# A change to a kernel

A Trainium2 kernel in raw Bass. Each change is traced through the code before it is run; then its result is given, and at the end why.

## The inputs

From the reference program:

~~~python
kernel_name = 'mk_metaformer_d1_conv_nhwc128_d72e9c'
~~~

The reference program's inputs, by name, type and shape:

~~~text
x: float32 [4, 128, 128, 128]
L0_conv_A_kernel: float32 [128, 7, 7]
L0_conv_B_kernel: float32 [128, 7, 7]
L0_conv_gate_A_kernel: float32 [128, 7, 7]
L0_conv_gate_B_kernel: float32 [128, 7, 7]
L0_conv_W_out: float32 [128, 128]
L0_conv_b_out: float32 [128]
L0_ffn_router_w: float32 [128, 8]
L0_ffn_router_b: float32 [8]
L0_ffn_expert_w: float32 [8, 128, 128]
L0_ffn_expert_b: float32 [8, 128]
~~~

## The kernel

This version passes the check below. Parts that the changes do not touch are left out, as marked.

~~~python
import concourse.bass as bass
from concourse import mybir
from contextlib import ExitStack
def metaformer_layer(nc, x, A_kernel, B_kernel, gate_A_kernel, gate_B_kernel, W_out, b_out,
                     router_w, router_b, expert_w, expert_b, out):
    f32, f16, bf16 = mybir.dt.float32, mybir.dt.float16, mybir.dt.bfloat16
    i32, u32 = mybir.dt.int32, mybir.dt.uint32
    ALU = mybir.AluOpType
    ACT = mybir.ActivationFunctionType
    AX = mybir.AxisListType.X
    NB, H, W, C = x.shape
    E = router_w.shape[1]
    KS = A_kernel.shape[1]
    RAD = KS // 2
    STEPS = 8
    PAIR = 2
    PAIRS = NB // PAIR
    R = 4
    QI = H // R
    Q = PAIR * QI
    HP = H + 2 * RAD
    NT = 2 * KS * 2
    SPAN = 16
    DIAG = 2 * (SPAN - 1 + RAD) + 1
    MID = SPAN - 1 + RAD
    GRP = 2
    KSC = 256.0
    EPS_SCAN, EPS1, EPS2 = 1e-6, 1e-6, 1e-5
    F0 = 1.0 - 2.0 ** -STEPS
    CW = 2 * KS - 1
    CR = NB * CW
    HALF = E // 2
    LN_EXP_SET = 6
    DVE_LN = 2
    def dve_rows(k):
        return R - 1 if k % 2 == 0 else R
# ... lines 37 to 39 left out
    with ctx:
        def sb(name, shape, dt):
            return ctx.enter_context(nc.sbuf_tensor(name, shape, dt))
        def pb(name, shape, dt):
            return ctx.enter_context(nc.psum_tensor(name, shape, dt))
        def sem(name):
            return ctx.enter_context(nc.semaphore(name))
        XN = sb("XN", [128, C, PAIR * HP, 2], f16)
# ... lines 48 to 73 left out
        NSC = 5
        GB, BB, EW, RW, EB = range(NSC)
# ... lines 76 to 78 left out
        KAP, IKAP, NSG, SBV, ISE, SR, SEB, KWE = range(8)
# ... lines 80 to 100 left out
        def ytmp(n):
            return ys[:, n * 512:(n + 1) * 512].rearrange("p (s n) -> p s n", s=2)
# ... lines 103 to 105 left out
        def tmp(n):
            used[0] += n
            return xnf[:, used[0] - n:used[0]]
# ... lines 109 to 133 left out
        NCV = 3
# ... lines 135 to 137 left out
        PT = pb("PT", [128, R, W], f32)
        PX = pb("PX", [128, R, W], f32)
        PW = pb("PW", [128, R, C], f32)
        PM = pb("PM", [128, 512], f32)
        PY = [pb(f"PY{i}", [128, 512], f32) for i in range(4)]
        PR = PM[:, 0:R * E]
        PWT = PM[0:96, 256:256 + 64].bitcast(f16)
        tbl = nc.dram_tensor("circulant_table", [C, DIAG, NT], f16).ap()
        fixed = nc.dram_tensor("corner_rows", [CR, KS, C], f32).ap()
# ... lines 147 to 198 left out
        lg_ready = sem("lg_ready")
# ... lines 200 to 212 left out
        wTs_ready = sem("wTs_ready")
# ... lines 214 to 223 left out
        block = ctx.enter_context(nc.Block())
        def loop(eng, a, b, step, body, peel=False):
            if peel or b - a <= step:
                for k in range(min(step, b - a)):
                    body(a, k)
                a += step
            if a >= b:
                return
            assert (b - a) % step == 0
            with eng.Fori(0, (b - a) // step, 1) as turn:
                for k in range(step):
                    body(turn * step + a, k)
        def wait_pos(eng, s, value, at_least_one):
            if at_least_one:
                eng.wait_ge(s, value)
        NW_IN = 4 + 3 + 12 + 1 + 1
        PARTS = ((0, CW // 2, H - CW // 2), (CW // 2, CW - CW // 2, 0))
        @block.sync
        def _(sp):
# ... lines 243 to 272 left out
            for pair in range(PAIRS):
                n0, m0 = pair * Q, pair * C
                def ln_load(q, k):
                    if not (pair == 0 and isinstance(q, int) and q + k < 4):
                        sp.wait_ge(ln_hi, q + (n0 + k - 3))
                    sp.dma_start(xin[:, k % 4], xt[:, bass.ds((q + (n0 + k)) * R, R), :])\
                      .then_inc(x_in[k % 4], 16)
# ... lines 280 to 287 left out
                    def band(p0, w0, w1, wrap=0):
                        v0, v1 = W - w1, W - w0
                        diag = v0 + p0 - (W - 1) + wrap
                        src = bass.AP(tensor=tbl.tensor, offset=(c + g) * (DIAG * NT) + (MID + diag) * NT,
                                      ap=[[NT, SPAN], [DIAG * NT, GRP], [1, (v1 - v0) * NT]])
                        dst = circ[p0:p0 + SPAN, slot:slot + GRP, v0:v1, :].rearrange("p c w n -> p c (w n)")
                        sp.dma_start(dst, src).then_inc(circ_in[k], 16)
# ... lines 295 to 303 left out
                def x2_load(q, k, first, last):
# ... lines 305 to 322 left out
                    sp.dma_start(xin[W - RAD:W, slot, r0:r1],
                                 fixed[f0:f0 + r1 - r0, 0:RAD].rearrange("r w c -> w r c"))\
                      .then_inc(x2_in[slot], 16)
                def ahead(q, k, first=False, last=False):
                    sp.wait_ge(acc_ready, q + (n0 + k + 1))
                    x2_load(q, k + 4, first, last)
                def store(q, k):
                    n = q + (n0 + k)
                    sp.wait_ge(out_ready, n + 1)
                    sp.dma_start(ot[:, bass.ds(n * R, R), :], outs[:, k % 2]).then_inc(out_sent[k % 2], 16)
                def both(q, k):
                    ahead(q, k)
                    store(q, k)
# ... lines 336 to 339 left out
                for q in range(QI - 8, QI):
                    ahead(0, q, q + 4 == QI, q + 4 == QI - 1)
                    store(0, q)
                loop(sp, QI, Q - 8, 4, both)
                for q in range(Q - 8, Q):
                    if q + 4 < Q:
                        ahead(0, q, False, q + 4 == Q - 1)
                    store(0, q)
            for k in range(2):
                sp.wait_ge(out_sent[k], 16 * PAIRS * Q // 2)
        @block.gpsimd
        def _(g):
# ... lines 352 to 374 left out
            for pair in range(PAIRS):
                n0, m0 = pair * Q, pair * C
                def ln_root(q, k):
                    n = q + (n0 + k)
                    g.wait_ge(ln_aggr, n + 1)
                    g.tensor_tensor(ve[:, k % 2], mv[:, k % 2, :, 1], epst[:, 0], ALU.add)\
                     .then_inc(ln_ve, 1)
                    g.wait_ge(ln_ve, n + 1)
                    g.tensor_tensor(rstd[:, k % 2], ve[:, k % 2], mhalf[:, 0:R], ALU.pow).then_inc(ln_rstd, 1)
                def ln_low(q, k):
                    n = q + (n0 + k)
                    g.wait_ge(ln_hi, n + 1)
                    at = (q + k) * R + ((q + k) // QI) * (2 * RAD) + RAD
                    view = XN[:, :, bass.ds(at, R), :]
                    g.tensor_tensor(view[:, :, :, 1], xc[:, k % 2].rearrange("p r c -> p c r"),
                                    view[:, :, :, 0], ALU.subtract).then_inc(ln_lo, 1)
                def ln_both(q, k):
                    ln_root(q, k + 1)
                    ln_low(q, k)
                if pair:
                    g.wait_ge(xc2_ready, n0)
                ln_root(0, 0)
                loop(g, 0, Q - 2, 2, ln_both)
                ln_both(0, Q - 2)
                ln_low(0, Q - 1)
# ... lines 400 to 404 left out
                def h_low(c, k):
                    m = c + (m0 + k)
                    g.wait_ge(h_hi, m + 1)
                    view = XN[:, bass.ds(c + k, 1), :, :].rearrange("p o (b r) l -> p (o b) r l", b=PAIR)
                    g.tensor_tensor(view[:, :, RAD:RAD + H, 1],
                                    t_hp[:, k % 2].rearrange("p (b r) -> p b r", b=PAIR),
                                    view[:, :, RAD:RAD + H, 0], ALU.subtract).then_inc(h_lo, 1)
                loop(g, 0, C, 2, h_low)
                def root2(q, k):
                    n = q + (n0 + k)
                    g.wait_ge(ag2, n + 1)
                    g.tensor_tensor(ve[:, k % 2], mv[:, k % 2, :, 1], epst[:, 1], ALU.add)\
                     .then_inc(ve2, 1)
                    g.wait_ge(ve2, n + 1)
                    g.tensor_tensor(rstd[:, k % 2], ve[:, k % 2], mhalf[:, 0:R], ALU.pow).then_inc(rstd2, 1)
                def spread(q, k):
                    n = q + (n0 + k)
                    s = k % 2
                    g.wait_ge(w2_ready, n + 1)
                    g.tensor_tensor(wt1[:, :, :], oh1[:, :, :],
                                    w1[:, :].unsqueeze(2).broadcast_to([128, R, E]), ALU.mult).then_inc(wt_ready, 1)
                    g.tensor_tensor(wt2[:, :, :], oh2[:, :, :],
                                    w2[:, :].unsqueeze(2).broadcast_to([128, R, E]), ALU.mult).then_inc(wt_ready, 1)
                    g.wait_ge(wt_ready, 2 * n + 2)
                    wait_pos(g, acc_ready, n - 1, not (isinstance(q, int) and n < 2))
                    g.tensor_tensor(wsel[:, s], wt1[:, :, :], wt2[:, :, :], ALU.add).then_inc(w_ready, 1)
                def spread_low(q, k):
                    n = q + (n0 + k)
                    g.wait_ge(wh_ready, n + 1)
                    g.tensor_tensor(wcat[:, 1], wscl[:, :], wcat[:, 0], ALU.subtract).then_inc(wcat_ready, 1)
                def sum_row(q, k, r):
                    n = q + (n0 + k)
                    yr = ys[:, r * 512:(r + 2) * 512] if r >= dve_rows(k) else ys[:, r * 512:(r + 1) * 512]
                    g.wait_ge(act_part, n * R + r + 1)
                    if r >= dve_rows(k):
                        g.tensor_tensor(yr[:, 0:512], yr[:, 0:512], yr[:, 512:1024], ALU.add).then_inc(sum_8, 1)
                        count = n // 2 if isinstance(n, int) else (q + n0) // 2 + k // 2
                        g.wait_ge(sum_8, count + 1)
                    g.tensor_tensor(yr[:, 0:256], yr[:, 0:256], yr[:, 256:512], ALU.add).then_inc(sum_a, 1)
                    g.wait_ge(sum_a, n * R + r + 1)
                    wait_pos(g, out_ready, n, not (isinstance(q, int) and n < 1))
                    g.tensor_tensor(ysum[:, r], yr[:, 0:128], yr[:, 128:256], ALU.add).then_inc(sum_b, 1)
                def final(q, k):
                    n = q + (n0 + k)
                    g.wait_ge(sum_b, R * n + R)
                    g.wait_ge(acc_ready, n + 1)
                    g.tensor_tensor(outs[:, k % 2], acc[:, k % 2], ysum[:, :, :], ALU.add).then_inc(out_ready, 1)
                def step(t, k, a2, a1, a0):
                    if a2:
                        root2(t, k + 2)
                    if a0:
                        sum_row(t, k, 0)
                        sum_row(t, k, 1)
                        sum_row(t, k, 2)
                    if a1:
                        spread(t, k + 1)
                    if a0:
                        sum_row(t, k, 3)
                    if a1:
                        spread_low(t, k + 1)
                    if a0:
                        final(t, k)
                step(0, -2, True, False, False)
                step(0, -1, True, True, False)
                loop(g, 0, Q - 4, 4, lambda t, k: step(t, k, True, True, True),
                     pair == 0)
                for k in range(Q - 4, Q):
                    step(0, k, k + 2 < Q, k + 1 < Q, True)
        @block.scalar
        def _(a):
            a.add_instruction(mybir.InstLoadActFuncSet(
                name=nc.get_next_instruction_name(), act_func_set_id=LN_EXP_SET, ins=[], outs=[],
                engine=mybir.EngineType.Activation))
            def corner(src, dst, func, **kw):
                a.activation(dst, src, func, **kw).then_inc(setup_a, 1)
            a.wait_ge(setup_p, P_CXT)
            corner(PT[:, :, :].rearrange("p r w -> p (r w)")[:, 0:7 * CR],
                   cxT[:, 0:7].rearrange("p w r -> p (w r)"), ACT.Copy)
            corner(PX[:, :, :].rearrange("p r w -> p (r w)")[:, 0:6 * CR],
                   cxT[:, 7:13].rearrange("p w r -> p (w r)"), ACT.Copy)
            flat = [ccv[:, k].rearrange("p w r -> p (w r)") for k in range(NCV)]
            a.wait_ge(setup_v, S_CCONV)
            corner(flat[0], ctm[0], ACT.Exp, scale=-1.0)
# ... lines 488 to 495 left out
            for pair in range(PAIRS):
                n0, m0 = pair * Q, pair * C
                def ln_high(q, k):
                    n = q + (n0 + k)
                    a.wait_ge(nmr_ready, n + 1)
                    wait_pos(a, ln_lo, n - 1, not (isinstance(q, int) and n < 2))
                    for r in range(DVE_LN, R):
                        ins = a.activation(xc[:, k % 2, r], xin[:, k % 4, r], ACT.Identity,
# ... lines 504 to 508 left out
                    a.activation(XN[:, :, bass.ds(at, R), 0], xc[:, k % 2].rearrange("p r c -> p c r"),
                                 ACT.Copy).then_inc(ln_hi, 1)
                loop(a, 0, Q, 4, ln_high, pair == 0)
                def gate(c, k):
                    m = c + (m0 + k)
                    a.wait_ge(conv_done, m + 1)
                    wait_pos(a, gate_rec, m - 1, not (isinstance(c, int) and m < 2))
                    a.activation(t_eg[:, k % 2], PY[k % 4][:, 0:256], ACT.Exp,
                                 scale=sc[:, NSG:NSG + 1]).then_inc(gate_exp, 1)
                def softplus_log(c, k):
                    m = c + (m0 + k)
                    s = k % 2
                    a.wait_ge(val, m + 1)
                    wait_pos(a, h_sum, m - 1, not (isinstance(c, int) and m < 2))
                    a.activation(t_l[:, s], t_v[:, s], ACT.Abs).then_inc(absv, 1)
                    a.wait_ge(absv, m + 1)
                    a.activation(t_l[:, s], t_l[:, s], ACT.Exp, scale=-1.0).then_inc(expn, 1)
                    a.wait_ge(expn, m + 1)
                    a.activation(t_l[:, s], t_l[:, s], ACT.Ln, bias=1.0).then_inc(logp, 1)
                def conv_end(c, k):
                    gate(c, k + 1)
                    softplus_log(c, k)
                gate(0, 0)
                loop(a, 0, C - 4, 4, conv_end, pair == 0)
                for k in range(C - 4, C - 1):
                    conv_end(0, k)
                softplus_log(0, C - 1)
                def h_copy(q, k):
                    n = q + (n0 + k)
                    a.wait_ge(t1_done, n + 1)
                    wait_pos(a, wout_done, n, not (isinstance(q, int) and n < 1))
                    a.activation(hT[:, :, :], PT[:, :, :], ACT.Copy).then_inc(hT_ready, 1)
                def x_high(q, k):
                    n = q + (n0 + k)
                    a.wait_ge(t2_done, n + 1)
                    wait_pos(a, moe_done, (n - 1) * R, not (isinstance(q, int) and n < 2))
                    a.activation(xTh[:, k % 2], PX[:, :, :], ACT.Copy).then_inc(xTh_ready, 1)
                def w_copy(q, k):
                    n = q + (n0 + k)
                    a.wait_ge(wT_done, n + 1)
                    wait_pos(a, pb_done, n, not (isinstance(q, int) and n < 1))
                    a.activation(wTs[:, :], PWT, ACT.Copy).then_inc(wTs_ready, 1)
                def weigh(q, k, r):
                    n = q + (n0 + k)
                    a.wait_ge(moe_done, n * R + r + 1)
                    a.wait_ge(w_ready, n + 1)
                    wait_pos(a, sum_b, (n - 1) * R + r + 1, not (isinstance(q, int) and n < 1))
                    halves = (1, 0) if r >= dve_rows(k) else (1,)
                    for place, s in enumerate(halves):
                        for e in range(HALF):
                            at = r * 512 + (place * HALF + e) * C
                            ins = a.activation(ys[:, at:at + C], PY[2 * (r % 2) + s][:, e * C:(e + 1) * C],
                                               ACT.Copy, scale=wsel[:, k % 2, r, s * HALF + e:s * HALF + e + 1])
                    ins.then_inc(act_part, 1)
                def normalise(q, k):
                    n = q + (n0 + k)
                    a.wait_ge(nmr2, n + 1)
                    wait_pos(a, t2_done, n - 1, not (isinstance(q, int) and n < 2))
                    for r in range(R):
                        ins = a.activation(xc[:, k % 2, r], x1[:, k % 4, r], ACT.Identity,
                                           scale=rstd[:, k % 2, r:r + 1], bias=nmr[:, k % 2, r:r + 1])
                    ins.then_inc(xc2_ready, 1)
                def w_parts(q, k):
                    n = q + (n0 + k)
                    a.wait_ge(w_ready, n + 1)
                    wait_pos(a, wT_done, n, not (isinstance(q, int) and n < 1))
                    a.activation(wscl[:, :], wsel[:, k % 2].rearrange("p r e -> p (r e)"), ACT.Copy,
                                 scale=sc[:, KWE:KWE + 1]).then_inc(wscl_ready, 1)
                    a.wait_ge(wscl_ready, n + 1)
                    a.activation(wcat[:, 0:3:2], wscl[:, :].unsqueeze(1).broadcast_to([128, 2, R * E]),
                                 ACT.Copy).then_inc(wh_ready, 1)
                def gap_exp(q, k):
                    n = q + (n0 + k)
                    a.wait_ge(gap_ready, n + 1)
                    a.activation(eg2[:, :], gap[:, :], ACT.Exp).then_inc(e_ready, 1)
                def step(t, k, a2, a1, a0):
                    if a2:
                        h_copy(t, k + 2)
                    if a0:
                        weigh(t, k, 0)
                        w_copy(t, k)
                    if a1:
                        x_high(t, k + 1)
                    if a0:
                        weigh(t, k, 1)
                    if a2:
                        normalise(t, k + 2)
                    if a0:
                        weigh(t, k, 2)
                    if a1:
                        gap_exp(t, k + 1)
                    if a0:
                        weigh(t, k, 3)
                    if a1:
                        w_parts(t, k + 1)
                step(0, -2, True, False, False)
                step(0, -1, True, True, False)
                loop(a, 0, Q - 4, 4, lambda t, k: step(t, k, True, True, True),
                     pair == 0)
                for k in range(Q - 4, Q):
                    step(0, k, k + 2 < Q, k + 1 < Q, True)
        @block.vector
        def _(v):
            done = [0]
            def setup(ins):
                done[0] += 1
                ins.then_inc(setup_v, 1)
                v.wait_ge(setup_v, done[0])
            def after(name):
                assert done[0] == SETUP[name], (name, done[0])
            v.wait_ge(weights_in, 16 * NW_IN)
            v.wait_ge(consts, 4)
            v.wait_ge(zeroed, 4)
            for col, src in ((GB, kraw[:, 0]), (BB, kraw[:, 1])):
                setup(v.tensor_reduce(w_abs[:, col:col + 1], src.rearrange("p i j -> p (i j)"), AX, ALU.max,
                                      apply_absolute_value=True))
# ... lines 625 to 639 left out
            def scale(dst, src, *ops):
                (o1, v1), (o2, v2) = ops if len(ops) == 2 else (ops[0], (None, None))
                if o2 is None:
                    setup(v.tensor_scalar(sc[:, dst:dst + 1], src, v1, None, o1))
                else:
                    setup(v.tensor_scalar(sc[:, dst:dst + 1], src, v1, v2, o1, o2))
            WS = 1.0 / KSC
# ... lines 647 to 698 left out
            L = CR - 2 * RAD
# ... lines 700 to 750 left out
            for pair in range(PAIRS):
                n0, m0 = pair * Q, pair * C
                def ln_stat(q, k):
                    n = q + (n0 + k)
                    nd = n // 4 if isinstance(n, int) else (q + n0) // 4 + k // 4
                    v.wait_ge(x_in[k % 4], nd * 16 + 16)
                    for r in range(R):
                        ins = v.bn_stats(stats[:, k % 2, r], xin[:, k % 4, r])
                    ins.then_inc(ln_stats, 1)
                def ln_moments(q, k):
                    for r in range(R):
                        ins = v.bn_aggr(mv[:, k % 2, r], stats[:, k % 2, r])
                    ins.then_inc(ln_aggr, 1)
                def ln_apply(q, k):
                    n = q + (n0 + k)
                    v.wait_ge(ln_rstd, n + 1)
                    wait_pos(v, ln_lo, n - 1, not (isinstance(q, int) and n < 2))
                    v.scalar_tensor_tensor(out=nmr[:, k % 2], in0=mv[:, k % 2, :, 0], scalar=-1.0,
                                           in1=rstd[:, k % 2], op0=ALU.mult, op1=ALU.mult)\
                     .then_inc(nmr_ready, 1)
                    for r in range(DVE_LN):
                        ins = v.tensor_scalar(xc[:, k % 2, r], xin[:, k % 4, r], mv[:, k % 2, r, 0:1],
                                              rstd[:, k % 2, r:r + 1], ALU.subtract, ALU.mult)
                    ins.then_inc(ln_xc, 1)
                def ln_both(q, k):
                    ln_stat(q, k + 1)
                    v.wait_ge(ln_stats, q + (n0 + k + 2))
                    ln_apply(q, k)
                    ln_moments(q, k + 1)
# ... lines 780 to 790 left out
                def value(c, k):
# ... lines 792 to 797 left out
                    v.wait_ge(gate_rec, m + 1)
                    wait_pos(v, absv, m - 1, not (isinstance(c, int) and m < 2))
                    v.scalar_tensor_tensor(out=t_v[:, s], in0=PY[k % 4][:, 256:512], scalar=sc[:, SBV:SBV + 1],
                                           in1=t_rs[:, s], op0=ALU.mult, op1=ALU.mult).then_inc(val, 1)
# ... lines 802 to 804 left out
                def finish(c, k):
                    m = c + (m0 + k)
                    s = k % 2
                    v.wait_ge(logp, m + 1)
                    v.wait_ge(relu, m + 1)
                    wait_pos(v, h_lo, m - 1, not (isinstance(c, int) and m < 2))
                    v.scalar_tensor_tensor(out=t_hp[:, s], in0=t_l[:, s], scalar=sc[:, KAP:KAP + 1],
                                           in1=t_relu[:, s], op0=ALU.mult, op1=ALU.add).then_inc(h_sum, 1)
                    v.wait_ge(h_sum, m + 1)
                    view = XN[:, bass.ds(c + k, 1), :, :].rearrange("p o (b r) l -> p (o b) r l", b=PAIR)
                    v.tensor_copy(view[:, :, RAD:RAD + H, 0],
                                  t_hp[:, s].rearrange("p (b r) -> p b r", b=PAIR)).then_inc(h_hi, 1)
                def conv_end(c, k):
                    value(c, k + 1)
                    finish(c, k)
                value(0, 0)
                loop(v, 0, C - 4, 4, conv_end, pair == 0)
                for k in range(C - 4, C - 1):
                    conv_end(0, k)
                finish(0, C - 1)
                def residual(q, k):
                    n = q + (n0 + k)
                    nd = n // 4 if isinstance(n, int) else (q + n0) // 4 + k // 4
                    v.wait_ge(wout_done, n + 1)
                    v.wait_ge(x2_in[k % 4], nd * 16 + 16)
                    v.scalar_tensor_tensor(out=x1[:, k % 4], in0=PW[:, :, :], scalar=sc[:, IKAP:IKAP + 1],
                                           in1=xin[:, k % 4], op0=ALU.mult, op1=ALU.add).then_inc(x1_ready, 1)
                def stat(q, k, r):
                    if r == 0:
                        v.wait_ge(x1_ready, q + (n0 + k + 1))
                    ins = v.bn_stats(stats[:, k % 2, r], x1[:, k % 4, r])
                    if r == R - 1:
                        ins.then_inc(st2, 1)
                def moments(q, k):
                    for r in range(R):
                        ins = v.bn_aggr(mv[:, k % 2, r], stats[:, k % 2, r])
                    ins.then_inc(ag2, 1)
                def mean_root(q, k):
                    n = q + (n0 + k)
                    v.wait_ge(rstd2, n + 1)
                    wait_pos(v, xc2_ready, n - 1, not (isinstance(q, int) and n < 2))
                    v.scalar_tensor_tensor(out=nmr[:, k % 2], in0=mv[:, k % 2, :, 0], scalar=-1.0,
                                           in1=rstd[:, k % 2], op0=ALU.mult, op1=ALU.mult).then_inc(nmr2, 1)
                def x_low(q, k):
                    n = q + (n0 + k)
                    v.wait_ge(xTh_ready, n + 1)
                    v.tensor_tensor(xTl[:, k % 2], PX[:, :, :], xTh[:, k % 2], ALU.subtract)\
                     .then_inc(xTl_ready, 1)
                def route(q, k):
                    n = q + (n0 + k)
                    v.wait_ge(router_done, n + 1)
                    v.scalar_tensor_tensor(out=lg[:, :, :].rearrange("p r e -> p (r e)"), in0=PR,
                                           scalar=sc[:, SR:SR + 1],
                                           in1=rb4[:, :, :].rearrange("p r e -> p (r e)"),
                                           op0=ALU.mult, op1=ALU.add).then_inc(lg_ready, 1)
                def largest(q, k):
                    for r in range(R):
                        ins = v.max(mx[:, r], lg[:, r])
                    ins.then_inc(mx_ready, 1)
                def places(q, k):
                    n = q + (n0 + k)
                    v.wait_ge(mx_ready, n + 1)
                    v.tensor_tensor(gap[:, :], mx[:, :, 1], mx[:, :, 0], ALU.subtract).then_inc(gap_ready, 1)
                    for r in range(R):
                        ins = v.max_index(mi[:, r], mx[:, r], lg[:, r])
                    ins.then_inc(mi_ready, 1)
                def one_hot(q, k):
                    n = q + (n0 + k)
                    v.wait_ge(mi_ready, n + 1)
                    wait_pos(v, wt_ready, 2 * n, not (isinstance(q, int) and n < 1))
                    for o, j in ((oh1, 0), (oh2, 1)):
                        ins = v.tensor_tensor(o[:, :, :], iota8[:, :, :],
                                              mi[:, :, j:j + 1].broadcast_to([128, R, E]), ALU.is_equal)
                    ins.then_inc(oh_ready, 1)
                def denominator(q, k):
                    n = q + (n0 + k)
                    v.wait_ge(e_ready, n + 1)
                    v.tensor_scalar(wden[:, :], eg2[:, :], 1.0, sc[:, ISE:ISE + 1], ALU.add, ALU.mult)\
                     .then_inc(wden_ready, 1)
                def first_share(q, k):
                    v.wait_ge(wden_ready, q + (n0 + k + 1))
                    v.reciprocal(w1[:, :], wden[:, :]).then_inc(w1_ready, 1)
                def second_share(q, k):
                    v.wait_ge(w1_ready, q + (n0 + k + 1))
                    v.tensor_tensor(w2[:, :], eg2[:, :], w1[:, :], ALU.mult).then_inc(w2_ready, 1)
                def weigh(q, k, r, e):
                    n = q + (n0 + k)
                    if r >= dve_rows(k):
                        return
                    pair_sum = (dve_rows(0) + dve_rows(1)) * HALF
                    before = (q + (n0 + k - k % 2)) * (pair_sum // 2) \
                        + (dve_rows(0) * HALF if k % 2 else 0)
                    if e == 0:
                        v.wait_ge(moe_done, n * R + r + 1)
                        v.wait_ge(w_ready, n + 1)
                        if r == 0 and not (isinstance(q, int) and n < 2):
                            v.wait_ge(out_sent[k % 2], (n // 2 if isinstance(n, int)
                                                        else (q + n0) // 2 + k // 2) * 16)
                    else:
                        v.wait_ge(dve_part, before + (r * HALF + e))
                    py = PY[2 * (r % 2)]
                    v.scalar_tensor_tensor(out=acc[:, k % 2, r], in0=py[:, e * C:(e + 1) * C],
                                           scalar=wsel[:, k % 2, r, e:e + 1],
                                           in1=acc[:, k % 2, r] if e else x1[:, k % 4, r],
                                           op0=ALU.mult, op1=ALU.add).then_inc(dve_part, 1)
                def bias(q, k):
                    n = q + (n0 + k)
                    rows = dve_rows(k)
                    v.wait_ge(pb_done, n + 1)
                    if rows < R:
                        v.scalar_tensor_tensor(out=acc[:, k % 2, rows:R], in0=PW[:, rows:R],
                                               scalar=sc[:, SEB:SEB + 1], in1=x1[:, k % 4, rows:R],
                                               op0=ALU.mult, op1=ALU.add)
                    pair_sum = (dve_rows(0) + dve_rows(1)) * HALF
                    before = (q + (n0 + k - k % 2)) * (pair_sum // 2)
                    v.wait_ge(dve_part, before + (pair_sum if k % 2 else dve_rows(0) * HALF))
                    v.scalar_tensor_tensor(out=acc[:, k % 2, 0:rows], in0=PW[:, 0:rows],
                                           scalar=sc[:, SEB:SEB + 1], in1=acc[:, k % 2, 0:rows],
                                           op0=ALU.mult, op1=ALU.add).then_inc(acc_ready, 1)
                def step(t, k, a2, a1, a0):
                    if a2:
                        residual(t, k + 2)
                    if a0:
                        weigh(t, k, 0, 0)
                    if a2:
                        stat(t, k + 2, 0)
                    if a0:
                        weigh(t, k, 0, 1)
                    if a2:
                        stat(t, k + 2, 1)
                    if a0:
                        weigh(t, k, 0, 2)
                    if a2:
                        stat(t, k + 2, 2)
                    if a0:
                        weigh(t, k, 0, 3)
                    if a2:
                        stat(t, k + 2, 3)
                    if a1:
                        x_low(t, k + 1)
                    if a2:
                        v.wait_ge(st2, t + (n0 + k + 3))
                    if a0:
                        weigh(t, k, 1, 0)
                    if a2:
                        moments(t, k + 2)
                    if a0:
                        weigh(t, k, 1, 1)
                        weigh(t, k, 1, 2)
                    if a2:
                        mean_root(t, k + 2)
                    if a0:
                        weigh(t, k, 1, 3)
                    if a1:
                        route(t, k + 1)
                        v.wait_ge(lg_ready, t + (n0 + k + 2))
                    if a0:
                        weigh(t, k, 2, 0)
                    if a1:
                        largest(t, k + 1)
                    if a0:
                        weigh(t, k, 2, 1)
                    if a1:
                        places(t, k + 1)
                    if a0:
                        weigh(t, k, 2, 2)
                    if a1:
                        one_hot(t, k + 1)
                    if a0:
                        weigh(t, k, 2, 3)
                        weigh(t, k, 3, 0)
                    if a1:
                        denominator(t, k + 1)
                    if a0:
                        weigh(t, k, 3, 1)
                    if a1:
                        first_share(t, k + 1)
                    if a0:
                        weigh(t, k, 3, 2)
                    if a1:
                        second_share(t, k + 1)
                    if a0:
                        weigh(t, k, 3, 3)
                        bias(t, k)
                step(0, -2, True, False, False)
                step(0, -1, True, True, False)
                loop(v, 0, Q - 4, 4, lambda t, k: step(t, k, True, True, True),
                     pair == 0)
                for k in range(Q - 4, Q):
                    step(0, k, k + 2 < Q, k + 1 < Q, True)
        @block.tensor
        def _(p):
            p.wait_ge(consts, 4)
            p.wait_ge(setup_v, S_ABS)
            p.transpose(PM[0:NSC, 0:128], w_abs, identf[:, :]).then_inc(setup_p, 1)
            p.wait_ge(setup_v, S_DIAG)
            p.matmul(PM[:, 128:128 + NSC], onesf[0:NSC, :], diag5[0:NSC], start=True, stop=True)\
             .then_inc(setup_p, 1)
            p.wait_ge(setup_v, S_DIAG + 1)
            p.matmul(PM[0:1, 256:256 + C], onesf[:, 0:1], w_raw, start=True, stop=True).then_inc(setup_p, 1)
            p.wait_ge(setup_v, S_CXN)
            for w in range(CW):
                bank, at = (PT, w) if w < 7 else (PX, w - 7)
                ins = p.transpose(bank[:, :, :].rearrange("p r w -> p (r w)")[:, at * CR:(at + 1) * CR],
                                  cxn[0:CR, w], identf[0:CR, 0:CR])
# ... lines 1010 to 1016 left out
            for pair in range(PAIRS):
                n0, m0 = pair * Q, pair * C
                def conv(c, k):
                    m = c + (m0 + k)
                    cg = (c + m0) // 4
                    p.wait_ge(circ_in[(k % 4) // GRP], (cg + (k // 4 + 1)) * (16 * 10))
                    wait_pos(p, val, m - 3, not (isinstance(c, int) and m < 4))
                    view = XN[:, bass.ds(c + k, 1), :, :].rearrange("p o (b r) l -> p (o b) r l", b=PAIR)
                    for cv in range(2):
                        into = PY[k % 4][:, cv * 256:(cv + 1) * 256].rearrange("p (b r) -> p b r", b=PAIR)
                        for i in range(KS):
                            for part, (wl, xl) in enumerate(((0, 0), (0, 1), (1, 0))):
                                ins = p.matmul(into, circ[:, k % 4, :, (cv * KS + i) * 2 + wl],
                                               view[:, :, 2 * RAD - i:2 * RAD - i + H, xl],
                                               start=(i == 0 and part == 0), stop=(i == KS - 1 and part == 2))
                    ins.then_inc(conv_done, 1)
                p.wait_ge(halo, 2 * PAIR * (pair + 1))
                if pair == 0:
                    p.wait_ge(setup_v, S_CFIX)
                else:
                    p.wait_ge(act_part, n0 * R)
                    p.wait_ge(dve_part, n0 // 2 * (dve_rows(0) + dve_rows(1)) * HALF)
                loop(p, 0, C, 4, conv, pair == 0)
                def turn_h(q, k):
                    n = q + (n0 + k)
                    wait_pos(p, hT_ready, n, not (isinstance(q, int) and n < 1))
                    at = (q + k) * R + ((q + k) // QI) * (2 * RAD) + RAD
                    for r in range(R):
                        for part in range(2):
                            src = XN[:, :, bass.ds(at + r, 1), part].rearrange("p c o -> p (c o)")
                            ins = p.matmul(PT[:, r], src, mirror[:, :], start=part == 0, stop=part == 1)
                    ins.then_inc(t1_done, 1)
                def project(q, k):
                    n = q + (n0 + k)
                    p.wait_ge(hT_ready, n + 1)
                    wait_pos(p, x1_ready, n, not (isinstance(q, int) and n < 1))
                    wait_pos(p, acc_ready, n - 2, not (isinstance(q, int) and n < 3))
                    for r in range(R):
                        p.matmul(PW[:, r], ones3[:, :], brow[:, :], start=True, stop=False)
                        ins = p.matmul(PW[:, r], hT[:, r], wf[:, :], start=False, stop=True)
                    ins.then_inc(wout_done, 1)
                def turn_x(q, k):
                    n = q + (n0 + k)
                    p.wait_ge(xc2_ready, n + 1)
                    wait_pos(p, xTl_ready, n, not (isinstance(q, int) and n < 1))
                    for r in range(R):
                        ins = p.transpose(PX[:, r], xc[:, k % 2, r], identf[:, :])
                    ins.then_inc(t2_done, 1)
                def router(q, k):
                    n = q + (n0 + k)
                    p.wait_ge(xTl_ready, n + 1)
                    wait_pos(p, wTs_ready, n, not (isinstance(q, int) and n < 1))
                    for r in range(R):
                        into = PR[:, r * E:(r + 1) * E]
                        p.matmul(into, xTh[:, k % 2, r], rwh[:, :], start=True, stop=False)
                        p.matmul(into, xTh[:, k % 2, r], rwl[:, :], start=False, stop=False)
                        ins = p.matmul(into, xTl[:, k % 2, r], rwh[:, :], start=False, stop=True)
                    ins.then_inc(router_done, 1)
                def turn_w(q, k):
                    n = q + (n0 + k)
                    p.wait_ge(wcat_ready, n + 1)
                    p.transpose(PWT, wcat[:, :, :].rearrange("p k e -> p (k e)"), ident[:, :]).then_inc(wT_done, 1)
                def bias(q, k, ahead):
                    n = q + (n0 + k)
                    p.wait_ge(wTs_ready, n + 1)
                    p.wait_ge(x1_ready, n + 1 + ahead)
                    p.matmul(PW[:, :, :], wTs[:, :], bblk[:, :, :], start=True, stop=True).then_inc(pb_done, 1)
                def experts(q, k, r):
                    n = q + (n0 + k)
                    n4 = n * R + r
                    if not (isinstance(q, int) and n4 < 2):
                        p.wait_ge(act_part, n4 - 1)
                        pair_sum = (dve_rows(0) + dve_rows(1)) * HALF
                        before = (q + (n0 + k - k % 2)) * (pair_sum // 2)
                        if r >= 2:
                            rows = (dve_rows(0) if k % 2 else 0) + min(r - 1, dve_rows(k))
                        elif k % 2:
                            rows = min(r + R - 1, dve_rows(0))
                        else:
                            rows = min(r + R - 1, dve_rows(1)) - dve_rows(1)
                        p.wait_ge(dve_part, before + rows * HALF)
                    b0, b1 = PY[2 * (r % 2)], PY[2 * (r % 2) + 1]
                    wh = [weh[:, s * HALF:(s + 1) * HALF].rearrange("p e c -> p (e c)") for s in range(2)]
                    wl = [wel[:, s * HALF:(s + 1) * HALF].rearrange("p e c -> p (e c)") for s in range(2)]
                    hi, lo = xTh[:, k % 2, r], xTl[:, k % 2, r]
                    for s, bank in ((0, b0), (1, b1)):
                        p.matmul(bank[:, :], hi, wh[s], start=True, stop=False)
                        p.matmul(bank[:, :], hi, wl[s], start=False, stop=False)
                        ins = p.matmul(bank[:, :], lo, wh[s], start=False, stop=True)
                    ins.then_inc(moe_done, 1)
                def step(t, k, a2, a1, a0):
                    if a2:
                        turn_h(t, k + 2)
                    if a0:
                        experts(t, k, 0)
                        turn_w(t, k)
                    if a2:
                        project(t, k + 2)
                    if a1:
                        turn_x(t, k + 1)
                    if a0:
                        experts(t, k, 1)
                    if a1:
                        router(t, k + 1)
                    if a0:
                        experts(t, k, 2)
                        bias(t, k, 2 if a2 else 1 if a1 else 0)
                        experts(t, k, 3)
                p.wait_ge(h_lo, m0 + C)
                step(0, -2, True, False, False)
                step(0, -1, True, True, False)
                loop(p, 0, Q - 4, 4, lambda t, k: step(t, k, True, True, True),
                     pair == 0)
                for k in range(Q - 4, Q):
                    step(0, k, k + 2 < Q, k + 1 < Q, True)
SETUP = {"ABS": 5, "DIAG": 7, "TABLE": 24, "B3": 42, "CVE": 45, "CXN": 46, "CCONV": 96, "CVAL": 103,
         "CDELTA": 114, "CFIX": 116}
S_ABS, S_DIAG, S_TABLE, S_B3, S_CVE, S_CXN, S_CCONV, S_CVAL, S_CDELTA, S_CFIX = SETUP.values()
P_ABST, P_MAX, P_COLSUM, P_CXT, P_CW = 1, 2, 3, 4, 5
A_CXT, A_GATES, A_ABS, A_EXPN, A_LN = 2, 4, 6, 7, 8
_INS = ["x", "L0_conv_A_kernel", "L0_conv_B_kernel", "L0_conv_gate_A_kernel", "L0_conv_gate_B_kernel",
        "L0_conv_W_out", "L0_conv_b_out", "L0_ffn_router_w", "L0_ffn_router_b", "L0_ffn_expert_w",
        "L0_ffn_expert_b"]
def kernel(**inputs):
    import numpy as _np
    import concourse.bacc as _bacc
    from concourse import mybir as _mybir
    from concourse.bass_utils import run_bass_kernel_spmd as _run
    nc = _bacc.Bacc("TRN2", target_bir_lowering=False, num_devices=1)
    arrays, args = {}, []
    for name in _INS:
        a = _np.ascontiguousarray(inputs[name])
        arrays[f"in_{name}_dram"] = a
        args.append(nc.dram_tensor(f"in_{name}_dram", a.shape, _mybir.dt.from_np(a.dtype),
                                   kind="ExternalInput").ap())
    args.append(nc.dram_tensor("out_dram", inputs["x"].shape, _mybir.dt.float32, kind="ExternalOutput").ap())
# ... lines 1153 to 1156 left out
~~~

## The check

Each version is built for the chip and then run in the instruction-level simulator with its race detector on. The run must end, and the outputs must be finite and agree with the reference within bounds. A version can fail by a data race, a semaphore race, a deadlock, NaN or inf, wrong values, a read of memory that it has not written, or a refusal by the build. The simulator fills memory that was never written with NaN and refuses most reads of bytes that still belong to an earlier tile.

## Change 1, to the kernel above

~~~diff
--- before.py
+++ after.py
@@ -449,27 +449,26 @@
                     g.wait_ge(sum_b, R * n + R)
                     g.wait_ge(acc_ready, n + 1)
                     g.tensor_tensor(outs[:, k % 2], acc[:, k % 2], ysum[:, :, :], ALU.add).then_inc(out_ready, 1)
-                def step(t, k, a2, a1, a0):
+                def step(t, k, a3, a2, a1, a0):
+                    if a0:
+                        sum_row(t, k, 0)
+                        sum_row(t, k, 1)
                     if a2:
                         root2(t, k + 2)
                     if a0:
-                        sum_row(t, k, 0)
-                        sum_row(t, k, 1)
                         sum_row(t, k, 2)
                     if a1:
                         spread(t, k + 1)
                     if a0:
                         sum_row(t, k, 3)
+                        final(t, k)
                     if a1:
                         spread_low(t, k + 1)
-                    if a0:
-                        final(t, k)
-                step(0, -2, True, False, False)
-                step(0, -1, True, True, False)
-                loop(g, 0, Q - 4, 4, lambda t, k: step(t, k, True, True, True),
-                     pair == 0)
+                for k in (-3, -2, -1):
+                    step(0, k, True, k > -3, k > -2, False)
+                loop(g, 0, Q - 4, 4, lambda t, k: step(t, k, True, True, True, True), pair == 0)
                 for k in range(Q - 4, Q):
-                    step(0, k, k + 2 < Q, k + 1 < Q, True)
+                    step(0, k, k + 3 < Q, k + 2 < Q, k + 1 < Q, True)
         @block.scalar
         def _(a):
             a.add_instruction(mybir.InstLoadActFuncSet(
@@ -581,32 +580,30 @@
                     n = q + (n0 + k)
                     a.wait_ge(gap_ready, n + 1)
                     a.activation(eg2[:, :], gap[:, :], ACT.Exp).then_inc(e_ready, 1)
-                def step(t, k, a2, a1, a0):
-                    if a2:
-                        h_copy(t, k + 2)
+                def step(t, k, a3, a2, a1, a0):
                     if a0:
                         weigh(t, k, 0)
+                        weigh(t, k, 1)
+                    if a1:
+                        x_high(t, k + 1)
+                    if a0:
+                        weigh(t, k, 2)
+                    if a1:
+                        gap_exp(t, k + 1)
+                    if a0:
                         w_copy(t, k)
-                    if a1:
-                        x_high(t, k + 1)
-                    if a0:
-                        weigh(t, k, 1)
+                        weigh(t, k, 3)
+                    if a3:
+                        h_copy(t, k + 3)
                     if a2:
                         normalise(t, k + 2)
-                    if a0:
-                        weigh(t, k, 2)
-                    if a1:
-                        gap_exp(t, k + 1)
-                    if a0:
-                        weigh(t, k, 3)
                     if a1:
                         w_parts(t, k + 1)
-                step(0, -2, True, False, False)
-                step(0, -1, True, True, False)
-                loop(a, 0, Q - 4, 4, lambda t, k: step(t, k, True, True, True),
-                     pair == 0)
+                for k in (-3, -2, -1):
+                    step(0, k, True, k > -3, k > -2, False)
+                loop(a, 0, Q - 4, 4, lambda t, k: step(t, k, True, True, True, True), pair == 0)
                 for k in range(Q - 4, Q):
-                    step(0, k, k + 2 < Q, k + 1 < Q, True)
+                    step(0, k, k + 3 < Q, k + 2 < Q, k + 1 < Q, True)
         @block.vector
         def _(v):
             done = [0]
@@ -921,77 +918,70 @@
                     v.scalar_tensor_tensor(out=acc[:, k % 2, 0:rows], in0=PW[:, 0:rows],
                                            scalar=sc[:, SEB:SEB + 1], in1=acc[:, k % 2, 0:rows],
                                            op0=ALU.mult, op1=ALU.add).then_inc(acc_ready, 1)
-                def step(t, k, a2, a1, a0):
+                def step(t, k, a3, a2, a1, a0):
+                    if a0:
+                        weigh(t, k, 0, 0)
+                        weigh(t, k, 0, 1)
+                        weigh(t, k, 0, 2)
+                        weigh(t, k, 0, 3)
+                        weigh(t, k, 1, 0)
+                        weigh(t, k, 1, 1)
                     if a2:
                         residual(t, k + 2)
                     if a0:
-                        weigh(t, k, 0, 0)
+                        weigh(t, k, 1, 2)
                     if a2:
                         stat(t, k + 2, 0)
-                    if a0:
-                        weigh(t, k, 0, 1)
-                    if a2:
                         stat(t, k + 2, 1)
                     if a0:
-                        weigh(t, k, 0, 2)
+                        weigh(t, k, 1, 3)
                     if a2:
                         stat(t, k + 2, 2)
-                    if a0:
-                        weigh(t, k, 0, 3)
-                    if a2:
                         stat(t, k + 2, 3)
                     if a1:
                         x_low(t, k + 1)
                     if a2:
                         v.wait_ge(st2, t + (n0 + k + 3))
                     if a0:
-                        weigh(t, k, 1, 0)
+                        weigh(t, k, 2, 0)
                     if a2:
                         moments(t, k + 2)
                     if a0:
-                        weigh(t, k, 1, 1)
-                        weigh(t, k, 1, 2)
+                        weigh(t, k, 2, 1)
+                    if a1:
+                        route(t, k + 1)
+                        v.wait_ge(lg_ready, t + (n0 + k + 2))
+                    if a0:
+                        weigh(t, k, 2, 2)
+                    if a1:
+                        largest(t, k + 1)
+                    if a0:
+                        weigh(t, k, 2, 3)
+                    if a1:
+                        places(t, k + 1)
+                    if a0:
+                        weigh(t, k, 3, 0)
+                    if a1:
+                        one_hot(t, k + 1)
+                        denominator(t, k + 1)
+                    if a0:
+                        weigh(t, k, 3, 1)
+                    if a1:
+                        first_share(t, k + 1)
+                    if a0:
+                        weigh(t, k, 3, 2)
+                    if a1:
+                        second_share(t, k + 1)
                     if a2:
                         mean_root(t, k + 2)
                     if a0:
-                        weigh(t, k, 1, 3)
-                    if a1:
-                        route(t, k + 1)
-                        v.wait_ge(lg_ready, t + (n0 + k + 2))
-                    if a0:
-                        weigh(t, k, 2, 0)
-                    if a1:
-                        largest(t, k + 1)
-                    if a0:
-                        weigh(t, k, 2, 1)
-                    if a1:
-                        places(t, k + 1)
-                    if a0:
-                        weigh(t, k, 2, 2)
-                    if a1:
-                        one_hot(t, k + 1)
-                    if a0:
-                        weigh(t, k, 2, 3)
-                        weigh(t, k, 3, 0)
-                    if a1:
-                        denominator(t, k + 1)
-                    if a0:
-                        weigh(t, k, 3, 1)
-                    if a1:
-                        first_share(t, k + 1)
-                    if a0:
-                        weigh(t, k, 3, 2)
-                    if a1:
-                        second_share(t, k + 1)
-                    if a0:
                         weigh(t, k, 3, 3)
                         bias(t, k)
-                step(0, -2, True, False, False)
-                step(0, -1, True, True, False)
-                loop(v, 0, Q - 4, 4, lambda t, k: step(t, k, True, True, True),
-                     pair == 0)
+                for k in (-3, -2, -1):
+                    step(0, k, True, k > -3, k > -2, False)
+                loop(v, 0, Q - 4, 4, lambda t, k: step(t, k, True, True, True, True), pair == 0)
                 for k in range(Q - 4, Q):
-                    step(0, k, k + 2 < Q, k + 1 < Q, True)
+                    step(0, k, k + 3 < Q, k + 2 < Q, k + 1 < Q, True)
         @block.tensor
         def _(p):
             p.wait_ge(consts, 4)
@@ -1104,31 +1094,31 @@
                         p.matmul(bank[:, :], hi, wl[s], start=False, stop=False)
                         ins = p.matmul(bank[:, :], lo, wh[s], start=False, stop=True)
                     ins.then_inc(moe_done, 1)
-                def step(t, k, a2, a1, a0):
-                    if a2:
-                        turn_h(t, k + 2)
-                    if a0:
-                        experts(t, k, 0)
-                        turn_w(t, k)
+                def step(t, k, a3, a2, a1, a0):
+                    if a0:
+                        experts(t, k, 1)
                     if a2:
                         project(t, k + 2)
                     if a1:
                         turn_x(t, k + 1)
                     if a0:
-                        experts(t, k, 1)
+                        experts(t, k, 2)
                     if a1:
                         router(t, k + 1)
                     if a0:
-                        experts(t, k, 2)
+                        turn_w(t, k)
+                        experts(t, k, 3)
                         bias(t, k, 2 if a2 else 1 if a1 else 0)
-                        experts(t, k, 3)
+                    if a3:
+                        turn_h(t, k + 3)
+                    if a1:
+                        experts(t, k + 1, 0)
                 p.wait_ge(h_lo, m0 + C)
-                step(0, -2, True, False, False)
-                step(0, -1, True, True, False)
-                loop(p, 0, Q - 4, 4, lambda t, k: step(t, k, True, True, True),
-                     pair == 0)
+                for k in (-3, -2, -1):
+                    step(0, k, True, k > -3, k > -2, False)
+                loop(p, 0, Q - 4, 4, lambda t, k: step(t, k, True, True, True, True), pair == 0)
                 for k in range(Q - 4, Q):
-                    step(0, k, k + 2 < Q, k + 1 < Q, True)
+                    step(0, k, k + 3 < Q, k + 2 < Q, k + 1 < Q, True)
 SETUP = {"ABS": 5, "DIAG": 7, "TABLE": 24, "B3": 42, "CVE": 45, "CXN": 46, "CCONV": 96, "CVAL": 103,
          "CDELTA": 114, "CFIX": 116}
 S_ABS, S_DIAG, S_TABLE, S_B3, S_CVE, S_CXN, S_CCONV, S_CVAL, S_CDELTA, S_CFIX = SETUP.values()
~~~

### Trace

1. The diff, in order.
 - GpSimd `step`: gains `a3`. `sum_row` 0 and 1 now precede `root2(k+2)`, and `final(k)` precedes `spread_low(k+1)`. Touches ys, ysum, rstd, wsel, wcat, outs; semaphores sum_a/sum_b, rstd2, w_ready, wcat_ready, out_ready.
 - Scalar `step`: `h_copy` runs three rows ahead and sits late; `w_copy(k)` moves to after `gap_exp(k+1)`; `normalise` moves late. Touches hT, wTs, xTh, xc; semaphores hT_ready, wTs_ready, xTh_ready, xc2_ready.
 - Vector `step`: the order of `weigh` against `residual`, `stat`, `route`, `mean_root` changes. Touches x1, acc, nmr, lg.
 - Tensor `step`: `experts(k+1, 0)` moves to the end of the step, `turn_h` runs three ahead, and `turn_w(k)` moves from before `project` to after `router(k+1)`. Touches banks PT, PX, PW, PM and PY0..3.
 - All four: the prologue is k = -3, -2, -1, and the tail passes `k + 3 < Q`.

2. Prologue, hT and PT chain. `turn_h(n)` waits `hT_ready >= n`, `h_copy(n)` waits `t1_done >= n+1` and `wout_done >= n`, `project(n)` waits `hT_ready >= n+1`.
 - k=-3: `turn_h(0)` needs nothing; `h_copy(0)` gets t1_done=1.
 - k=-2: `project(0)` gets hT_ready=1 and makes wout_done=1; `turn_h(1)` needs hT_ready 1; `h_copy(1)` needs wout_done 1 and t1_done 2.
 - k=-1: `project(1)` needs hT_ready 2 and x1_ready 1, which `residual(0)` supplied at k=-2. `turn_h(2)` needs hT_ready 2. `h_copy(2)` needs wout_done 2.
 One hT and one PT suffice with the longer lead, because each rewrite waits for the previous reader.

3. Does `experts(k+1, 0)` at the end of step k read xTh/xTl before they exist, or overwrite PY0/PY1 early? `router(k+1)` precedes it on the same in-order queue and has already waited `xTl_ready >= k+2`, and x_low itself waited xTh_ready. For the banks with k+1 even, `p.wait_ge(act_part, n4 - 1)` with n4 = 4(k+1) asks 4k+3, meaning rows 0..2 of k. The dve row count is `min(3, 4) - 4 = -1`, also through row 2 of an odd k. With k+1 odd it is `min(3, 3) = 3`, through row 2 of an even k. PY0/PY1 were last used by row 2, so the reuse is guarded. The moe_done order 0,1,2,3,0 is unchanged.

4. PW. `project(k+2)` waits `acc_ready >= k` (bias of k-1 consumed) and `x1_ready >= k+2`. The tensor `bias(k)` then waits `x1_ready >= k+3`, i.e. `residual(k+2)` has read PW. Vector does `residual(k+2)` after `weigh(k,1,1)`, which needs moe_done 4k+2 from `experts(k,1)`; the tensor queue puts that ahead of `project(k+2)`. No cycle in that pair.

5. rstd/mv/nmr. Could `root2(k+2)` overwrite rstd[k%2] before `normalise(k)` reads it? root2 waits ag2 from `moments(k+2)`, which on Vector follows `x_low(k+1)`, which waits xTh_ready k+2 from Scalar's `x_high(k+1)`; that instruction sits a step after `normalise(k)` on the strict-FIFO Scalar queue. The overwrite is ordered.

6. PM and wTs. The writers and waits are:
 - `router(n)`: `wait_pos(p, wTs_ready, n, not (isinstance(q, int) and n < 1))`
 - `turn_w(n)`: waits `wcat_ready >= n+1`, increments wT_done.
 - `w_copy(n)`: `a.wait_ge(wT_done, n + 1)`, then `.then_inc(wTs_ready, 1)`.
 Among printed lines, only `w_copy` increments wTs_ready, so wTs_ready reaches n only after `w_copy(n-1)`, which needs `turn_w(n-1)`. That wait protects PM: PR and PWT are both slices of bank PM.
 The old tensor step issued `turn_w(k)` before `router(k+1)`. The new one is
 `if a1: router(t, k + 1)` and then `if a0: turn_w(t, k)`.
 Is the wait for `router(k+1)` then met by an earlier step?

7. By hand in pair 0, where n0=0.
 - k=-1: `router(0)`, n=0, integer q, so the wait is skipped. No turn_w, as a0 is False. `experts(0,0)` runs.
 - k=0: the loop peels its first trips for pair 0, so t is the integer 0. Tensor does `experts(0,1)` (n4=1, no wait), `project(2)`, `turn_x(1)`, then `experts(0,2)`, which waits act_part >= 1. Scalar `weigh(0,0)` can supply that, with w_ready=1 from `spread(0)` at k=-1. Next comes `router(1)`: n=1, so it waits `wTs_ready >= 1`.
 - wTs_ready is 0. `w_copy(0)` on Scalar waits `wT_done >= 1`.
 - wT_done is raised only by `turn_w(0)`, which stands after `router(1)` on the tensor queue, behind its wait.
 So Tensor waits on Scalar for `w_copy(0)`, and Scalar waits on Tensor for `turn_w(0)`. The Trainium skill's tensor engine page lets LDWEIGHTS be pulled ahead but keeps MATMULs in program order, and a transpose is a MATMUL, so `turn_w(0)` cannot pass the blocked router.

8. Could the cycle be avoided by a different count? Not with the router's wait as it stands: `w_copy(n)` increments `wTs_ready` once, so the semaphore counts exactly one per row, as the tensor `bias(n)` with its wait `wTs_ready >= n + 1` expects, and `w_copy(0)` brings it from 0 to 1. A middle trip has the same shape: at k=8 `router(9)` asks 9, while `turn_w(8)` has yet to issue. In the tail, k=Q-2 asks for Q-1 in the same way. The stop is independent of timing.

9. Everything else follows the stop. Scalar first gets through `weigh(0,1)`, `x_high(1)` and `weigh(0,2)`. `gap_exp(1)` then needs gap_ready 2, which needs `route(1)` on Vector, which waits `router_done >= 2`. So Scalar in fact parks at `gap_exp(1)` ahead of `w_copy(0)`, a second edge that also leads back to `router(1)`. Vector parks at `route(1)`. GpSimd parks at `spread(1)`, on w2_ready. SP waits on acc_ready.

10. Does anything fail before k=0 of the feed-forward phase? The convolution and layer norm code is untouched. The prologue steps traced in 2 and 7 wait on suppliers issued earlier or in the same step by another engine. `PY` in `experts(0,0)` comes after `p.wait_ge(h_lo, m0 + C)`, so the convolution banks have been read. Bodies of `ln_high`, `value` and `x2_load` are partly left out, as are `circ_load` and `kernel`; none of them is edited or decides this.

11. Weighing: the hT, PT, PW, PY and rstd moves close on printed waits. The move of `turn_w(k)` behind `router(k+1)` makes the router wait for a copy whose input is issued later on its own queue. It is certain on every schedule and first met at row 1 of pair 0. The forecast is a deadlock.

Verdict before the run: it deadlocks (chance of passing: 2 in 100).

### Result

The version deadlocked.

~~~text
DeadlockException: Deadlock detected!
simulate(): machine quiescent with 40 timeline(s) still parked — deadlock:
  core 0 I-10392: parked on SemWait { wait: SyncWait { sync_type: semaphore, id: 181, ant_name: Some("acc_ready"), wait_mode: sem_ge_reg, wait_value: None, wait_reg: Some("SP_tmp_255") }, receive_overhead_ns: 0 }
  core 0 I-1096: parked on SemWait { wait: SyncWait { sync_type: semaphore, id: 167, ant_name: Some("w2_ready"), wait_mode: sem_ge_imm, wait_value: Some(2), wait_reg: None }, receive_overhead_ns: 35 }
  core 0 I-2427: parked on SemWait { wait: SyncWait { sync_type: semaphore, id: 163, ant_name: Some("gap_ready"), wait_mode: sem_ge_imm, wait_value: Some(2), wait_reg: None }, receive_overhead_ns: 8 }
  core 0 I-4708: parked on SemWait { wait: SyncWait { sync_type: semaphore, id: 158, ant_name: Some("router_done"), wait_mode: sem_ge_imm, wait_value: Some(2), wait_reg: None }, receive_overhead_ns: 7 }
[cut]
~~~

## Trying a fix

Steps 7 and 9 found it: `router_done` 2 parks `route(1)`, `gap_ready` 2 parks `gap_exp(1)`, and `w2_ready` 2 parks `spread(1)`. Both `turn_w(k)` and `w_copy(k)` must precede what feeds on `router(k+1)`; mending either alone leaves a cycle. `acc_ready` follows.

~~~diff
--- before.py
+++ after.py
@@ -589,8 +589,8 @@
                     if a0:
                         weigh(t, k, 2)
+                        w_copy(t, k)
                     if a1:
                         gap_exp(t, k + 1)
                     if a0:
-                        w_copy(t, k)
                         weigh(t, k, 3)
                     if a3:
@@ -1104,8 +1104,8 @@
                     if a0:
                         experts(t, k, 2)
+                        turn_w(t, k)
                     if a1:
                         router(t, k + 1)
                     if a0:
-                        turn_w(t, k)
                         experts(t, k, 3)
                         bias(t, k, 2 if a2 else 1 if a1 else 0)
~~~

`turn_w(k)` now needs only `wcat_ready` from the previous step, and `w_copy(k)` follows it and `bias(k-1)`. That releases `router(k+1)`, then `gap_exp(k+1)`. The guards of bank PM keep their old meaning, and no count changes. `weigh(k,2)` before `w_copy(k)` closes no cycle, since `experts(k,2)` precedes `turn_w(k)`. The remaining risk is a fault in the longer lead or at the pair boundary that the early stop hid. Chance of passing: 90 in 100.

The patched version passed the check.

The run confirms that the two restored orders remove the deadlock and that no hidden fault stops the check; the patched version was not run on a chip. It cures the fault but gives up `turn_w(k)` after `router(k+1)` and `w_copy(k)` after `gap_exp(k+1)`. "Both `turn_w(k)` and `w_copy(k)` must precede what feeds on `router(k+1)`" is inexact: `turn_w(k)` has to precede the router itself, while its wait keeps its count.

## Why change 1 failed

A wait can be met only if no increment that it counts depends on work issued behind it on its own in-order queue. Before the change, `turn_w(k)` stood ahead of `router(k+1)`, and `w_copy(k)` ahead of `gap_exp(k+1)`. A chip would hang too (not run): the Trainium skill's tensor engine page keeps MATMULs in program order, and its hang guide lists unsatisfiable semaphore waits as a cause.

The trace in hindsight. The forecast of the deadlock was right, and steps 6, 7 and 9 hold the deciding argument.

Step 5 is false in "sits a step after `normalise(k)`": `normalise(k)` is issued in Scalar's step k-2 and `x_high(k+1)` in step k, two steps later. The order it concludes still holds.

Step 7's "Scalar waits on Tensor for `turn_w(0)`" names a dependency but not where Scalar parks. Step 9 corrects it, and its second edge is why the patched version moves `w_copy` as well.

The failing run reached the moves of steps 3 to 5 only at their first rows. The patched version keeps them, and its pass took them through all rows, though no run tested each of them alone.

To carry over. When a change swaps two blocks on one engine's queue, recompute each wait's count for the first trip that issues the wait and for a middle trip, and check that no needed increment depends on a block now issued behind that wait, even through another engine.
